# A change to a kernel

A Trainium2 kernel in raw Bass. Each change is traced through the code before it is run; then its result is given, and at the end why.

## The inputs

From the reference program:

~~~python
kernel_name = 'mk_gnn_preln_d4_gnn_r16_7fd9a1'
~~~

The reference program's inputs, by name, type and shape:

~~~text
x: float32 [6250, 256]
src: int32 [100000]
dst: int32 [100000]
edge_type_2: int32 [100000]
L0_gnn_W_in: float32 [256, 256]
L0_gnn_b_in: float32 [256]
L0_gnn_W_agg: float32 [3, 256, 256]
L0_gnn_W_self: float32 [3, 256, 256]
L0_gnn_b_hid: float32 [3, 256]
L0_gnn_W_out: float32 [256, 256]
L0_gnn_b_out: float32 [256]
L1_gnn_W: float32 [256, 256]
L1_gnn_att_src: float32 [8, 32]
L1_gnn_att_dst: float32 [8, 32]
L1_gnn_bias: float32 [256]
L1_gnn_gamma: float32 [256]
L1_gnn_beta: float32 [256]
L2_gnn_W0: float32 [256, 256]
L2_gnn_b0: float32 [256]
L2_gnn_g0: float32 [256]
L2_gnn_beta0: float32 [256]
L2_gnn_W1: float32 [256, 256]
L2_gnn_b1: float32 [256]
L2_gnn_g1: float32 [256]
L2_gnn_beta1: float32 [256]
L3_gnn_W_rel: float32 [2, 256, 256]
L3_gnn_b_rel: float32 [2, 256]
L3_gnn_W_ih: float32 [1024, 256]
L3_gnn_b_ih: float32 [1024]
L3_gnn_b_hh: float32 [1024]
L3_gnn_W1: float32 [128, 256]
L3_gnn_b1: float32 [128]
L3_gnn_W2: float32 [128, 128]
L3_gnn_b2: float32 [128]
L3_gnn_W3: float32 [256, 128]
L3_gnn_b3: float32 [256]
~~~

## The kernel

This version passes the check below. Parts that the changes do not touch are left out, as marked.

~~~python
from contextlib import ExitStack
import concourse.bass as bass
from concourse import mybir
F32 = mybir.dt.float32
F32R = mybir.dt.float32r
I32 = mybir.dt.int32
I16 = mybir.dt.int16
BF16 = mybir.dt.bfloat16
ALU = mybir.AluOpType
ACT = mybir.ActivationFunctionType
AX = mybir.AxisListType.X
P = 128
LN_EPS = 1e-5
SLOPE = 0.2
def build(nc, io, out):
    N, D = io["x"].shape
    E = io["src"].shape[0]
    HEADS, DH = io["L1_gnn_att_src"].shape
    T = -(-N // P)
    NP = T * P
    C = -(-E // P)
    STEPS = C + T - 1
# ... lines 23 to 28 stand in the diff
    K = T // B
    assert K * B == T
    GW = D + HEADS
    NODE = 14
    assert 2 * NP <= 1 << NODE
    LAST = N - (T - 1) * P
    H2 = D // 2
    Q = D // P
    DG = 8
    FOLD = P // DG
    J = NP // FOLD
    assert J * FOLD == NP
    C2 = C // 2
    assert C2 * 2 == C
    PAIR = 2 * P
    BLOCKS = NP // DG
    MEETS = C2 + BLOCKS - 1
    SB2 = -(-MEETS // P)
    ROWS3 = 3 * J
    assert MEETS <= ROWS3 <= SB2 * P
# ... lines 49 to 52 left out
    assert (C2 - 1) // PART <= MORE
    PARTS = BLOCKS + MORE
    AT_ONCE = 8
    KT = PARTS * DG // P
    assert KT * P == PARTS * DG
    GT = 7
    NG = T // GT
    assert NG * GT == T
    COLS = GT * P
    SIZES = [3, 2] * 9 + [3, 3]
    assert sum(SIZES) == KT
    NC = len(SIZES)
    SLABS = 4
    assert NC % SLABS == 0
    FIRST_OF = [sum(SIZES[:c]) for c in range(NC)]
    ctx = ExitStack()
    with ctx:
# ... lines 70 to 97 left out
        SPARE = T
        idx_rel = sb("idx_rel", [P, SB * P], I16)
# ... lines 100 to 102 left out
        READ, WROTE, WRITE, ROWS = range(4)
        TW = 4
        turn_row = sb("turn_row", [1, TURNS * TW], I16)
        step_row = sb("step_row", [1, STEPS], I16)
        left_row = sb("left_row", [1, 4 * T], I16)
        wbuf = sb("wbuf", [P, Q, 1152])
# ... lines 109 to 137 left out
        s_hT = sb("s_hT", [P, Q, P])
        s_u = sb("s_u", [P, 2, Q, P])
        with ExitStack() as scope:
# ... lines 141 to 149 left out
            with ExitStack() as early:
# ... lines 151 to 166 left out
                turn_tmp = sb("turn_tmp", [1, 4, TURNS + T + 1], scope=early)
# ... lines 168 to 200 left out
        with ExitStack() as scope:
            ring = sb("ring", [P, U, GW], scope=scope)
            onehot = sb("onehot", [P, 2 * U, P], scope=scope)
            onehot_t = sb("onehot_t", [P, HALF, P], scope=scope)
            idx_slot = sb("idx_slot", [P, 2 * U], I32, scope=scope)
# ... lines 206 to 214 left out
            hT = sb("hT", [P, B * Q, P], scope=scope)
            tbuf = sb("tbuf", [P, B, GW], scope=scope)
            xb = sb("xb", [P, B, D], scope=scope)
# ... lines 218 to 220 left out
        homes = [ring[:, 0:HALF, :], ring[:, HALF:U, :], tbuf[:, B - HALF:B, :],
# ... lines 222 to 226 left out
        BANK_T, BANK_P = 5, 6
        GB = HALF
# ... lines 229 to 253 left out
        W, R, NLOADS = {}, {}, {}
# ... lines 255 to 264 left out
        W1_AT = 4 * D
        w2 = onehot_t[:, 0, :]
        w3 = hT[:, 2 * Q:3 * Q, :].rearrange("p q c -> p (q c)")
        bias_at = [D + n for n in (0, 4 * Q, 8 * Q, 8 * Q + 1)]
        b_ih, b_hh, b_1, b_2 = (pbuf[:, a:a + n] for a, n in zip(bias_at, (4 * Q, 4 * Q, 1, 1)))
        NLOADS["fi"] += 7
        fi_sums, fi_state, fi_1, fi_2 = hbuf[:, 0, :], hbuf[:, 1, :], hbuf[:, 2, 0:P], hbuf[:, 3, 0:P]
        fi_i, fi_g, fi_o, fi_cell, fi_3 = (xb[:, n, :] for n in range(5))
        b_rel = pbuf[:, 4 * D:4 * D + 2 * Q]
# ... lines 274 to 280 left out
        def params(dma, ph):
            done = sem(ph + "_params")
            ws, rs = LOADS[ph]
            for name, ap in ws:
                n = ap.shape[1]
                dma(wbuf[:, :, W[ph, name]:W[ph, name] + n], ap.rearrange("(q p) n -> p q n", p=P)).then_inc(done, 16)
# ... lines 287 to 291 left out
        BEFORE = ["in", "l0", "l1", "ga", "s0"]
# ... lines 293 to 335 left out
        ONCE = {"dve_made": [("pads_set", 1), ("consts", 1), ("rec2", 1), ("rec_by_dst", 1), ("bound2", 1), ("last_rec2_read", 1), ("bound2_read", 1),
                             ("chunk_i2", 1), ("blocks", 1), ("to_rows", 1), ("rows2_f", 2), ("more_rows", 1), ("bound", 1), ("bound_read", 1),
                             ("chunk_i", 1), ("tile_i", 1), ("edge_f", 2), ("turn_row", 1), ("tables_done", 1), ("deg_out", 1), ("w_att", 2 * Q),
# ... lines 339 to 360 left out
        def by_groups(eng, group):
            with eng.Fori(0, NG // 2) as i:
# ... lines 363 to 369 left out
        GAT, FI = range(2)
        HALVES, FIRST, FINAL = STEPS // HALF, 2, 4
        GAT_TURNS = (HALVES - FIRST - FINAL) // 4
        assert FIRST + 4 * GAT_TURNS + FINAL == HALVES
# ... lines 374 to 385 left out
        for g in ("gat", "fi"):
            for r in range(HOMES):
                loads = 16 * -(-(HALVES - r) // HOMES)
# ... lines 389 to 391 left out
                else:
                    share(g, f"rows{r}", f"gathered_half{r}", loads * HALF)
            if g == "gat":
                for r in range(GT):
                    share("x", f"again{r}", f"stream{r}", 16 * 2)
                share("x", "more_again", "x_rows_more", 32 * 2)
        def by_halves(eng, half, tiles=None):
            def run(n0, count, at):
                got = tiles(n0, count) if tiles else None
                for m in range(count):
                    n = n0 + m
                    half(n, (at + m) % 4, *([got[m]] if tiles else []))
            run(0, FIRST, 0)
            with eng.Fori(0, GAT_TURNS) as i:
                run(i * 4 + FIRST, 4, FIRST)
            run(HALVES - FINAL, FINAL, HALVES - FINAL)
        TAIL = 3
        BY_TURNS = T - TAIL
        LAYERS = ["1", "2", "3"]
# ... lines 411 to 416 stand in the diff
                with eng.Fori(0, BY_TURNS) as m:
                    if regs:
                        eng.load(regs, left_row[0:1, bass.ds(m * 4 + first, len(regs))])
                    slot(m + TURNS, *([eng.snap(r, min_val=0, max_val=BY_TURNS if first else SPARE + n) for n, r in enumerate(regs)] if regs else [None, None]))
            with eng.Else():
                skip()
            for j in range(TAIL):
                slot(TURNS + BY_TURNS + j, BY_TURNS + j, BY_TURNS + j)
        def batches(eng, step):
            with eng.Fori(0, K - 1) as k:
                step(k, True)
            step(K - 1, False)
        BUILD = 24
        assert BUILD % AT_ONCE == 0 and BUILD % 6 == 0 and MEETS % 2 == 0 and (T - 1) * BUILD <= MEETS <= T * BUILD
        def by_meets(eng, turn):
            turn(0, BUILD)
            with eng.Fori(1, T - 1) as t:
                turn(t, BUILD)
            turn(T - 1, MEETS - (T - 1) * BUILD)
        @block.sync
        def _(sp):
            def rows(ap, k):
                return tiled(ap)[:, bass.ds(k * B, B), :]
            def tile_rows(ap, t):
                return tiled(ap)[:, bass.ds(t, 1), :]
# ... lines 442 to 472 left out
            to_regs = [sp.alloc_register(f"sp_to{n}") for n in range(AT_ONCE)]
# ... lines 474 to 476 left out
            def build(t, steps):
                for s in range(steps):
                    if s % AT_ONCE == 0:
                        count = min(AT_ONCE, steps - s)
                        sp.load(to_regs[0:count], to_i[0:1, bass.ds(t * BUILD + s, count)])
                    if s == 10 and not (isinstance(t, int) and t == T - 1):
# ... lines 483 to 490 left out
                    to = sp.snap(to_regs[s % AT_ONCE], min_val=0, max_val=PARTS + AT_ONCE - 1)
                    sp.dma_start(blocks_of[bass.ds(to, 1), :, :].rearrange("o p j -> p o j"),
# ... lines 493 to 503 left out
            def table_after(p, b):
                tiles, ph = (b + 1) * GT, BEFORE[p]
                sp.wait_ge(*ev(ph + "_tab0", 16 + 16 * ((tiles + 1) // 2)))
                sp.wait_ge(*ev(ph + "_tab1", 16 + 16 * (tiles // 2)))
                table_in(p, b)
            def slab_in(p, k, c, i=None):
# ... lines 510 to 512 left out
                cols = bass.ds((k if i is None else i + k) * COLS, COLS)
                sp.dma_start(slab[:, c % SLABS, 0:SIZES[c], :].bitcast(F32),
                             tiled(adj[0:PARTS * DG, :])[:, FIRST_OF[c]:FIRST_OF[c] + SIZES[c], cols]).then_inc(sem(f"slab{c % SLABS}"), 16)
            def dense(p):
# ... lines 517 to 526 left out
                with sp.Fori(0, NG - 2) as i:
# ... lines 528 to 559 left out
            sp.wait_ge(*ev("mm", U + STEPS))
# ... lines 561 to 569 left out
            slot_regs = [sp.alloc_register(f"sp_slot{n}") for n in range(2)]
            out_t = out[0:(T - 1) * P, :].rearrange("(t p) c -> p t c", p=P)
            def result(n, tile, where, at):
                sp.dma_start(rb[:, 0:1, :], tiled(res_end)[:, bass.ds(tile, 1), :]).then_inc(sem(where + "_res"), 16)
                sp.wait_ge(*ev(where + "_res", at))
                sp.sem_inc(sem("slot_res"), 1)
                sp.wait_ge(*ev("fi_y", n + 1))
                if isinstance(tile, int) and tile == T - 1:
                    sp.dma_start(out[(T - 1) * P:N, :], tbuf[0:LAST, 0, 0:D]).then_inc(sem(where + "_out"), 16)
                else:
                    sp.dma_start(out_t[:, bass.ds(tile, 1), :], tbuf[:, 0:1, 0:D]).then_inc(sem(where + "_out"), 16)
                sp.wait_ge(*ev(where + "_out", at))
                sp.sem_inc(sem("slot_out"), 1)
            sp.wait_ge(*ev("x3_all_out", 1))
            with sp.Fori(0, TURNS) as i:
                sp.load(slot_regs[0:1], turn_row[0:1, bass.ds(i * TW + ROWS, 1)])
                result(i, sp.snap(slot_regs[0], min_val=0, max_val=BY_TURNS), "turns", i * 16 + 16)
            def left_result(n, tile, *_):
                if isinstance(n, int):
                    result(n, tile, "turns", 16 * (n - BY_TURNS + 1))
                else:
                    result(n, tile, "left", n * 16 + 16 * (1 - TURNS))
# ... lines 592 to 594 left out
            more_slots(sp, slot_regs[0], left_result, no_results, slot_regs[0:1], 2)
        @block.gpsimd
        def _(pool):
            halves = [pool.alloc_register(f"pool_half{r}") for r in range(HOMES)]
# ... lines 599 to 608 left out
            for n, e in enumerate(sorted(set(sum((TILE_STORES[ph] for ph in AFTER), [])))):
                nc.gpsimd.dma_start(spare[n:n + 1, :], zrows[0:1, :]).then_inc(sem("tile_" + e), 16)
            pool.wait_ge(*ev("chunk_i2", 1))
            for s in range(SB2):
                nc.gpsimd.indirect_dma_start(
                    out=rows2[:, s, :], out_offset=None, in_=recs2,
                    in_offset=bass.IndirectOffsetOnAxis(ap=chunk_i[:, s:s + 1], axis=0)).then_inc(sem("rows2"), 16)
            pool.wait_ge(*ev("chunk_i", 1))
            for s in range(SB):
                nc.gpsimd.indirect_dma_start(
                    out=edge_rows[:, s, :], out_offset=None, in_=recs,
                    in_offset=bass.IndirectOffsetOnAxis(ap=chunk_i1[:, s:s + 1], axis=0)).then_inc(sem("edge_rows"), 16)
            def build(t, steps):
                for s in range(steps):
                    if not isinstance(t, int) or t * BUILD + s >= 4:
                        pool.wait_ge(*ev("degrees", t * BUILD + (s - 3)))
                    nc.gpsimd.tensor_tensor(ends_fold[:, s % 4, :], fold[:], ends_all[:, bass.ds(t * BUILD + s, 1)].broadcast_to([P, FOLD]),
# ... lines 626 to 628 left out
            def tile_rows(ap, t):
                return tiled(ap)[:, bass.ds(t, 1), :]
# ... lines 631 to 636 left out
            def more_rows_in(p):
                for e in range(2):
                    nc.gpsimd.indirect_dma_start(
                        out=X[:, T + e, :].bitcast(F32), out_offset=None, in_=tables[TABLE_OF[p]],
                        in_offset=bass.IndirectOffsetOnAxis(ap=idx_more[:, e:e + 1], axis=0)).then_inc(sem(x_more(p)), 16)
# ... lines 642 to 696 left out
            def gathers(g):
                tab = (gat_table, rel_table)[g]
                def gather(n, r):
                    pool.wait_ge(*ev("idx_ready", n + (HALVES * g + 1)))
                    pool.reg_add(halves[r], halves[r], 1)
                    for u in range(HALF):
                        to = homes[r][:, u, :] if g == GAT else homes[r][:, u, 0:D]
                        nc.gpsimd.indirect_dma_start(
                            out=to, out_offset=None, in_=tab,
                            in_offset=bass.IndirectOffsetOnAxis(ap=idx_slot[:, r * HALF + u:r * HALF + u + 1], axis=0)
# ... lines 707 to 721 left out
            for r in range(2):
                nc.gpsimd.dma_start(b_rel[:, r * Q:(r + 1) * Q], io["L3_gnn_b_rel"][r].rearrange("(q p) -> p q", p=P),
# ... lines 724 to 732 left out
            def messages(k):
                for j in range(GT):
# ... lines 735 to 740 left out
                    nc.gpsimd.dma_start(rel_tiles[:, :, bass.ds(t, 1), :].rearrange("p r o c -> p r (o c)"),
# ... lines 742 to 748 left out
            nc.gpsimd.dma_start(wbuf[:, :, W1_AT:W1_AT + H2], io["L3_gnn_W1"].rearrange("(q p) n -> p q n", p=P)).then_inc(done, 16)
            nc.gpsimd.dma_start(w2, io["L3_gnn_W2"]).then_inc(done, 16)
            nc.gpsimd.dma_start(w3, io["L3_gnn_W3"]).then_inc(done, 16)
            for to, of in ((b_ih, io["L3_gnn_b_ih"]), (b_hh, io["L3_gnn_b_hh"]), (b_1, io["L3_gnn_b1"]), (b_2, io["L3_gnn_b2"])):
# ... lines 753 to 758 left out
            gathers(FI)
            pool.wait_ge(*ev("idx_ready", sum((pool.snap(r) for r in halves[1:]), pool.snap(halves[0]))))
        @block.tensor
        def _(pe):
            regs = [pe.alloc_register(f"pe_tile{u}") for u in range(4 * HALF)]
            def cols(at, n):
                return lambda q: wbuf[:, q, at:at + n]
            def transposed(ps, src):
                for q in range(Q):
                    last = nc.tensor.transpose(ps[:, q * P:(q + 1) * P], src[:, q * P:(q + 1) * P], ident[:])
                return last
            def product(ps, n, w):
                for q in range(Q):
                    last = nc.tensor.matmul(ps[:, 0:n], s_hT[:, q, :], w(q), start=(q == 0), stop=(q == Q - 1))
# ... lines 773 to 789 left out
                def f(t):
                    pe.wait_ge(*ev(ph + "_h", t + 2))
                    pe.wait_ge(*ev(ph + "_own", t + 1))
                    transposed(PS2, src).then_inc(sem(ph + "_T"), 1)
                return f
            def rows_P(ph):
                def f(t):
                    pe.wait_ge(*ev(ph + "_hT", t + 2))
                    pe.wait_ge(*ev(ph + "_lo", t + 1))
                    product(PS1, D, cols(W[ph, "agg"], D)).then_inc(sem(ph + "_P1"), 1)
                    product(PS2, D, cols(W[ph, "self"], D)).then_inc(sem(ph + "_P2"), 1)
# ... lines 801 to 828 left out
            def s1_U(t):
                pe.wait_ge(*ev("s1_hT", t + 2))
                pe.wait_ge(*ev("s1_v0", t + 1))
                for r, ps in enumerate((PS1, PS2)):
                    at = W["s1", f"R{r}"]
                    for b in range(Q):
                        for q in range(Q):
                            last = nc.tensor.matmul(ps[:, b * P:(b + 1) * P], wbuf[:, q, at + b * P:at + (b + 1) * P], s_hT[:, q, :],
                                                    start=(q == 0), stop=(q == Q - 1))
                    last.then_inc(sem(f"s1_P{r + 1}"), 1)
            def s1_V(t):
                for r, ps in enumerate((PS1, PS2)):
                    at = W["s1", f"R{r}"]
                    pe.wait_ge(*ev("s1_u1", t + 2))
                    for q in range(Q):
                        last = nc.tensor.matmul(ps, s_u[:, r, q, :], wbuf[:, q, at:at + D], start=(q == 0), stop=(q == Q - 1))
# ... lines 845 to 848 left out
            def dense(p, k0, i, ph, tile, pace):
                at_row = {}
                if ph:
                    for j in range(GT):
                        for after, stage in STAGES[ph]:
                            at_row.setdefault(min(pace * j + after, KT - 1), []).append((stage, tile(j)[0]))
                for c in range(NC):
                    for u in range(SIZES[c]):
                        d = FIRST_OF[c] + u
                        for stage, t in at_row.get(d, ()):
                            stage(t)
# ... lines 860 to 874 left out
            def passes(p):
# ... lines 876 to 878 left out
                if ph == "l2":
                    pe.wait_ge(*ev("w_att", 2 * Q))
                with pe.Fori(0, NG // 2) as i:
                    dense(p, 1, i, ph, tiles_of(0, i), GT)
                    dense(p, 2, i, ph, tiles_of(1, i), GT)
            def final_tiles(ph):
                for j in range(GT):
                    for after, stage in STAGES[ph]:
                        stage(tiles_of(NG - 1)(j)[0])
# ... lines 888 to 929 left out
            def build(t, steps):
                stages = {8: in_T1, 10: in_P1, 14: in_T2, 16: in_P2}
                for s in range(steps):
                    n, static = t * BUILD + s, isinstance(t, int)
                    if s in stages:
                        stages[s](t)
# ... lines 936 to 944 left out
            def degrees(t, s):
                pe.wait_ge(*ev("ends_fold", t * BUILD + (s + 1)))
                pe.wait_ge(*ev("staged", t * BUILD + (s + 1)))
                static = isinstance(t, int)
# ... lines 949 to 971 left out
            def step_tiles(n, count):
                nc.tensor.load(regs[0:count * HALF], step_row[0:1, bass.ds(n * HALF, count * HALF)])
                return [regs[m * HALF:(m + 1) * HALF] for m in range(count)]
            def logits(n, tiles):
                pe.wait_ge(*ev("oh_t", n + 1))
                if not (isinstance(n, int) and n == 0):
                    pe.wait_ge(*ev("z_less", n))
                for v in range(HALF):
                    last = nc.tensor.matmul(ps_log[:, v, :], onehot_t[:, v, :],
                                            dst_tab[:, bass.ds(nc.tensor.snap(tiles[v], min_val=0, max_val=T - 1), 1), :].rearrange("p t h -> p (t h)"),
                                            start=True, stop=True)
                last.then_inc(sem("log_mm"), 1)
            def gat_half(n, r, tiles):
                ahead = not isinstance(n, int) or n + 2 < HALVES
# ... lines 986 to 992 left out
                if ahead:
                    logits(n + 2, tiles)
            for n in range(2):
                onehots_T(n, n)
                logits(n, step_tiles(n, 1)[0])
            by_halves(pe, gat_half, lambda n, count: step_tiles(n + 2, count) if not isinstance(n, int) or n + 2 + count <= HALVES else
                       step_tiles(n + 2, count - 2) + [None] * 2)
            for bank, (name, items, at) in enumerate((("bs", 1, lambda t, j: acc[:, bass.ds(t, 1), 0:D].rearrange("p t c -> p (t c)")),
                                                      ("bv", B, lambda t, j: hbuf[:, j, :]))):
                def sums(k):
                    for j in range(B):
                        pe.wait_ge(*ev(name + "_rows", k * items + (j + 1 if items > 1 else 1)))
                        first, final = (isinstance(k, int) and k == m and j == n for m, n in ((0, 0), (K - 1, B - 1)))
# ... lines 1006 to 1008 left out
                with pe.Fori(1, K - 1) as k:
# ... lines 1010 to 1015 left out
            def ga_P(k, j):
                pe.wait_ge(*ev("ga_hT", k * B + (FREE + j + 1)))
                pe.wait_ge(*ev("ga_own_next", k * B + (j + 1)))
                for q in range(Q):
                    last = nc.tensor.matmul(psum[:, 4 + j % BANKS, 0:D], hT[:, j * Q + q, :], wbuf[:, q, W["ga", "W0"]:W["ga", "W0"] + D],
                                            start=(q == 0), stop=(q == Q - 1))
                last.then_inc(sem("ga_P"), 1)
            pe.wait_ge(*ev("ga_params", 16 * NLOADS["ga"]))
            with pe.Fori(0, K) as k:
# ... lines 1025 to 1032 left out
            def slot_T(n):
                pe.wait_ge(*ev("fi_sums", n + 1))
                pe.wait_ge(*ev("slot_hT", n + 1))
                pe.wait_ge(*ev("slot_taken", 2 * n + 1 if isinstance(n, int) else n * 2 + 1))
                transposed(psum[:, BANK_T, :], fi_sums).then_inc(sem("slot_T"), 1)
            def gates_P(bank, gates, b, unit):
                def f(n, *_):
                    if b == 0:
                        pe.wait_ge(*ev("slot_hT", n + 2))
                        pe.wait_ge(*ev("slot_taken", n * 2 + 1))
                    at = gates[b // Q] * D + b % Q * P
                    for q in range(Q):
                        last = nc.tensor.matmul(psum[:, bank, b * P:(b + 1) * P], wbuf[:, q, at:at + P], hT[:, q, :],
                                                start=(q == 0), stop=(q == Q - 1))
                    if b == len(gates) * Q - 1:
                        last.then_inc(sem("slot_P"), 1)
                return f
            def layer_P(unit, pairs, cols_n):
                def f(n, *_):
                    if unit == "1":
                        pe.wait_ge(*ev("fi_state", n + 1))
                    pe.wait_ge(*ev("layer_taken", layer_count(n, unit)))
                    for q, (a, b) in enumerate(pairs):
# ... lines 1056 to 1069 stand in the diff
                        pe.wait_ge(*ev("onehot", i * U + (ONEHOTS[FI] + u + 1)))
                        pe.wait_ge(*ev("summed", i * U + (STEPS + u + 1)))
# ... lines 1072 to 1085 stand in the diff
                    for n, name in enumerate(["slot_T"] + ["slot_P"] * 2 + ["layer_P"] * len(LAYERS)):
# ... lines 1087 to 1100 stand in the diff
                def f(t):
                    act.wait_ge(*ev(f"{ph}_{name}", t + 2))
                    act.wait_ge(*ev(f"{ph}_{hT_free[0]}", t + hT_free[1]))
                    nc.scalar.copy(s_hT[:, :, :].rearrange("p q c -> p (q c)"), ps).then_inc(sem(f"{ph}_h{name}"), 1)
                return f
            def high(ph, ps, stored, parity, place):
                act.wait_ge(*ev(f"{ph}_tab{parity}", place * 16 + 16))
                nc.scalar.copy(s_tab[:, parity, 0:D], ps).then_inc(sem(ph + "_hi"), 1)
            for a, to in enumerate((edge_col, edge_key)):
                for h in range(2):
                    act.wait_ge(*ev("rows2_T", 2 * a + h + 1))
                    for f in range(0, SB2, 4):
                        n = min(4, SB2 - f)
                        last = nc.scalar.copy(to[:, h, f * P:(f + n) * P], psT[:, f:f + n, :].rearrange("p f c -> p (f c)"))
                    last.then_inc(sem("rows2_T_read"), 1)
            for a, to in enumerate((keep_all, ends_all)):
                act.wait_ge(*ev("all_rows", a + 1))
                last = nc.scalar.copy(to[:].rearrange("p (b j) -> p b j", b=3), psum[:, 0:3, 0:J])
                last.then_inc(sem("all_rows_read"), 1)
            for a, to in enumerate((idx_rel, node_loc)):
# ... lines 1121 to 1135 left out
            def key_squares(t, m):
                for s in range(2 * m, 2 * m + 2):
                    for h in range(2):
                        last = nc.scalar.activation(key_sq[:, m % 3, s % 2, h, :], iota_row[:], ACT.Square,
                                                    bias=edge_key[:, h, bass.ds(t * BUILD + s, 1)], scale=-1.0)
                last.then_inc(sem("key_sq"), 1)
            def build(t, steps):
                stages = {2: in_sd, 4: in_h, 5: taken_T("in", "T1", PS2_IN, ("P3", 1)), 8: taken_T("in", "T2", PS2_IN, ("P1", 2)), 9: in_hi}
                for m in range(steps // 2):
                    n, static = t * (BUILD // 2) + m, isinstance(t, int)
                    if m in stages:
                        stages[m](t)
# ... lines 1148 to 1197 left out
            def put_indices(n, r, g, idx):
                static = isinstance(n, int) and n < 4
                act.wait_ge(*ev("mm", U + STEPS * g if static else n * HALF + (U + STEPS * g - 3 * HALF)))
                nc.scalar.copy(idx_slot[:, r * HALF:(r + 1) * HALF], idx[:, bass.ds(n * HALF, HALF)]).then_inc(sem("idx_ready"), 1)
# ... lines 1202 to 1210 left out
            def gat_half(n, r):
                for ahead, f in ((3, lambda: put_indices(n + 3, (r + 3) % 4, GAT, idx_by_dst)), (2, lambda: take_onehots(n + 2)),
                                 (1, lambda: weights(n + 1, (r + 1) % 4))):
                    if not isinstance(n, int) or n + ahead < HALVES:
# ... lines 1215 to 1223 left out
            def squares(k):
                act.wait_ge(*ev("bv_dev", k + 1))
                for j in range(B):
                    if not isinstance(k, int):
# ... lines 1228 to 1230 left out
            with act.Fori(1, K) as k:
# ... lines 1232 to 1239 left out
            with act.Fori(0, K) as k:
# ... lines 1241 to 1246 left out
                for j in range(B):
                    act.wait_ge(*ev("ga_T", k * B + (j + 1)))
                    nc.scalar.copy(hT[:, j * Q:(j + 1) * Q, :].rearrange("p q c -> p (q c)"), psum[:, j % BANKS, 0:Q * P]).then_inc(sem("ga_hT"), 1)
# ... lines 1250 to 1279 left out
            def s1(tile, k0, i):
# ... lines 1281 to 1285 left out
                for j in range(GT):
# ... lines 1287 to 1291 left out
                    for r, ps in enumerate((PS1, PS2)):
                        act.wait_ge(*ev("s1_P2", t + 2))
                        act.wait_ge(*ev("s1_P4", t + 1))
                        for q in range(Q):
                            last = nc.scalar.activation(s_u[:, r, q, :], ps[:, q * P:(q + 1) * P], ACT.Relu, bias=b_rel[:, r * Q + q:r * Q + q + 1])
# ... lines 1297 to 1308 left out
            left = act.alloc_register("act_left")
            columns = iter(range(64))
            def slot_take_T(n, *_):
                act.wait_ge(*ev("slot_T", n + 1))
                nc.scalar.copy(hT[:, 0:Q, :].rearrange("p q c -> p (q c)"), psum[:, BANK_T, 0:Q * P]).then_inc(sem("slot_hT"), 1)
            def fi_tanh(n, *_):
                act.wait_ge(*ev("fi_cell", n + 1))
                nc.scalar.activation(fi_cell, fi_cell, ACT.Tanh).then_inc(sem("fi_tanh"), 1)
            def gates(unit, bank, kinds):
                def f(n, *_):
                    act.wait_ge(*ev("slot_P", n * 2 + (1 if unit == "ig" else 2)))
                    for b, (gate, func, to) in enumerate(kinds):
                        for m in range(Q):
                            last = nc.scalar.activation(to[:, m * P:(m + 1) * P], psum[:, bank, (b * Q + m) * P:(b * Q + m + 1) * P], func,
                                                        bias=b_ih[:, gate * Q + m:gate * Q + m + 1])
                    last.then_inc(sem("slot_taken"), 1)
                return f
            def layer(unit, to, b):
                def f(n, *_):
# ... lines 1328 to 1342 stand in the diff
                with act.Fori(1, TURNS // 2 - 1) as i:
                    turn(i * 2, 0)
# ... lines 1345 to 1373 stand in the diff
            once_n = [0]
            def once(ins):
                once_n[0] += 1
                then(ins, "dve_once", once_n[0])
            def shifted(to, of, bits, op=ALU.logical_shift_left):
                once(V.tensor_scalar(to, of, bits, None, op0=op))
            def copied(to, of):
                return V.tensor_scalar(to, of, 1.0, None, op0=ALU.mult)
            V.memset(zeros[:], 0.0)
            V.memset(edges[:, 0:2, :], NP - 1)
            V.memset(edges[:, 2, :], 0)
            V.memset(zrows, 0.0).then_inc(sem("pads_set"), 1)
            starts = iter(range(64, 192))
            for names, value in (([f"tile_{e}" for e in sorted(set(sum(TILE_EVENTS.values(), [])))], 1),
                                 (("sp_tab0", "sp_own_out0"), 16),
                                 (("slot_hT", "slot_taken", "slot_out", "layer_taken"), 1)):
                for e in names:
                    at = next(starts)
                    V.memset(carrier[:, at:at + 1], 0.0).then_inc(sem(e), value)
            V.memset(turn_row[:], 0)
            V.memset(block_row[:], 0.0)
            V.memset(ones[:], 1.0).then_inc(sem("mm"), U)
            V.memset(carrier[:, 5:6], 0.0).then_inc(sem("summed"), GB)
# ... lines 1397 to 1513 left out
            n = TURNS + BY_TURNS
# ... lines 1515 to 1517 left out
            once(V.tensor_scalar(come_t[:, 0:TURNS], tile_row[:, 0:STEPS].rearrange("p (t u) -> p t u", u=U)[:, :, 0],
                                 float(BY_TURNS), None, op0=ALU.min))
            once(V.tensor_tensor_scan(done_t[:, 1:n + 1], all_ones[0:1, 0:n], come_t, 0.0, op0=ALU.add, op1=ALU.min))
            same, read = tiles_same[:, 0:n], tiles_read[:, 0:n]
            once(V.tensor_tensor(same, done_t[:, 0:n], done_t[:, 1:n + 1], ALU.is_equal))
            once(V.tensor_scalar(read, done_t[:, 0:n], -1.0, float(SPARE), op0=ALU.mult, op1=ALU.add))
            once(V.tensor_tensor(read, read, same, ALU.mult))
            once(V.tensor_tensor(read, read, done_t[:, 0:n], ALU.add))
            once(V.tensor_tensor(same, same, read, ALU.add))
            left_of = left_row[0:1, 0:4 * BY_TURNS].rearrange("p (m e) -> p m e", e=4)
            turns_of = turn_row[0:1, :].rearrange("p (t e) -> p t e", e=TW)
            for e, (at, tiles) in enumerate(((READ, read), (WRITE, same), (ROWS, done_t[:, 0:n]))):
                once(V.tensor_copy(turns_of[:, :, at], tiles[:, 0:TURNS]))
                once(V.tensor_copy(left_of[:, :, e], tiles[:, TURNS:n]))
            once(V.tensor_copy(turns_of[:, 1:TURNS, WROTE], same[:, 0:TURNS - 1]))
            then(V.tensor_copy(left_row[0:1, 4 * T - 1:4 * T], done_t[:, TURNS:TURNS + 1]), "turn_row")
            dve.wait_ge(*ev("edge_T_read", 2))
            once(V.tensor_scalar(idx_by_dst[:], idx_rel[:], float(NP), float(-NP), op0=ALU.is_ge, op1=ALU.mult))
            once(V.tensor_tensor(idx_by_dst[:], idx_by_dst[:], idx_rel[:], ALU.add))
# ... lines 1537 to 1571 left out
            def hot_columns(t, s):
                n, static = t * BUILD + s, isinstance(t, int)
                if not static or n >= 4:
                    dve.wait_ge(*ev("meet_mm", t * BUILD + (s - 3)))
                for h in range(2):
                    V.tensor_scalar(hot_j[:, s % 4, h, :], iota_j[:], edge_col[:, h, bass.ds(n, 1)], None, op0=ALU.is_equal).then_inc(sem("hot_j"), 1)
            def build(t, steps):
                stages = {0: in_stats, 1: in_moments, 2: in_variance, 6: in_scale, 7: in_shift, 12: in_h0, 20: in_rows}
                for s in range(steps):
                    n, static = t * BUILD + s, isinstance(t, int)
                    if s in stages:
                        stages[s](t)
# ... lines 1584 to 1590 left out
                    V.scalar_tensor_tensor(out=staged[:, s % AT_ONCE, :], in0=staged[:, (s - 1) % AT_ONCE, :].bitcast(F32),
                                           scalar=keep_all[:, bass.ds(n, 1)], in1=psum[:, s % 4, 0:J],
# ... lines 1593 to 1610 left out
            def mean_and_own(p, tile, k0, i, j):
# ... lines 1612 to 1616 left out
                V.scalar_tensor_tensor(out=g_x[:, j, :], in0=g_x[:, j, :], scalar=rdeg[:, bass.ds(t, 1)],
# ... lines 1618 to 1645 left out
            for a, name in enumerate(("att_src", "att_dst")):
                for q in range(Q):
                    once(V.tensor_tensor(s_xn[:], wbuf[:, q, wg:wg + D], row("l2", name), ALU.mult))
                    then(V.tensor_reduce(wbuf[:, q, wg + D + a * HEADS:wg + D + (a + 1) * HEADS], heads(s_xn[:]),
                                         axis=AX, op=ALU.add), "w_att", a * Q + q + 1)
            def l2(tile, k0, i):
                sums(2, tile, k0, i)
                mean_and_own(2, tile, k0, i, 0)
                for j in range(GT):
# ... lines 1655 to 1668 left out
                    at = bass.ds(t, 1)
# ... lines 1670 to 1684 left out
            def make_onehots(step, u):
                V.tensor_tensor(onehot[:, u:u + HALF, :], iota_row[:].unsqueeze(1).broadcast_to([P, HALF, P]),
                                node_loc[:, bass.ds(step, HALF)].unsqueeze(2).broadcast_to([P, HALF, P]),
                                ALU.is_equal).then_inc(sem("onehot"), HALF)
            def add_sums(step, g, bank, tile, w, wait=True):
                if wait:
                    dve.wait_ge(*ev("mm", step + (U + STEPS * g + 1)))
                dve.wait_ge(*ev("summed", step + (GB + STEPS * g)))
                a = acc[:, bass.ds(V.snap(tile, min_val=0, max_val=T - 1), 1), 0:w].rearrange("p t c -> p (t c)")
                V.tensor_tensor(a, a, psum[:, bank, 0:w], ALU.add).then_inc(sem("summed"), 1)
            def step_tiles(n, count):
                V.load(regs[0:count * HALF], step_row[0:1, bass.ds(n * HALF, count * HALF)])
                return [regs[m * HALF:(m + 1) * HALF] for m in range(count)]
            def gat_logits(n, r):
                if not isinstance(n, int) or n > 0:
# ... lines 1700 to 1706 left out
            def gat_half(n, r, tiles):
                first = isinstance(n, int) and n == 0
                dve.wait_ge(*ev("edge_w", n + 1))
                if not first:
                    dve.wait_ge(*ev("mm", n * HALF + U))
                for v in range(HALF):
                    if not first:
                        add_sums((n - 1) * HALF + v, GAT, v, tiles[v], GW, wait=False)
                    V.tensor_tensor(heads(homes[r][:, v, 0:D]), heads(homes[r][:, v, 0:D]),
                                    homes[r][:, v, D:GW].unsqueeze(2).broadcast_to([P, HEADS, DH]), ALU.mult).then_inc(sem("msg"), 1)
                if not isinstance(n, int) or n + 1 < HALVES:
                    gat_logits(n + 1, (r + 1) % 4)
                if not isinstance(n, int) or n + 3 < HALVES:
# ... lines 1720 to 1724 left out
            def last_tiles(n, count):
                if isinstance(n, int) and n == 0:
                    return [None] + step_tiles(0, count - 1)
                return step_tiles(n - 1, count)
            by_halves(dve, gat_half, last_tiles)
            for v, tile in enumerate(step_tiles(HALVES - 1, 1)[0]):
                add_sums((HALVES - 1) * HALF + v, GAT, v, tile, GW)
            dve.wait_ge(*ev("summed", GB + STEPS))
# ... lines 1733 to 1742 left out
            with dve.Fori(0, K) as k:
                t = bass.ds(k * B, B)
# ... lines 1745 to 1754 left out
            def deviations(k):
                t = bass.ds(k * B, B)
                if not isinstance(k, int):
# ... lines 1758 to 1760 left out
            with dve.Fori(1, K) as k:
# ... lines 1762 to 1769 left out
            def ga_x2(k, j):
                n = k * B + (j + 1)
                then(V.tensor_tensor(xb[:, j, :], acc[:, bass.ds(k * B + j, 1), 0:D].rearrange("p t c -> p (t c)"), bn_a[:], ALU.mult),
# ... lines 1773 to 1851 left out
            by_groups(dve, s1)
            dve.wait_ge(*ev("fi_params", 16 * NLOADS["fi"]))
            V.tensor_tensor(b_ih, b_ih, b_hh, ALU.add).then_inc(sem("fi_bias"), 1)
            summed_at = [None]
            columns = iter(range(16, 64))
            def fi_take_sums(n, r, w):
                dve.wait_ge(*ev("summed", summed_at[0]))
                copied(fi_sums, acc[:, bass.ds(r, 1), 0:D].rearrange("p t c -> p (t c)")).then_inc(sem("fi_sums"), 1)
            def fi_cells(n, r, w):
                dve.wait_ge(*ev("slot_taken", n * 2 + 2))
                V.tensor_tensor(fi_cell, fi_i, fi_g, ALU.mult).then_inc(sem("fi_cell"), 1)
            def fi_states(n, r, w):
                dve.wait_ge(*ev("fi_tanh", n + 1))
                dve.wait_ge(*ev("slot_taken", n * 2 + 3))
                V.tensor_tensor(fi_state, fi_o, fi_cell, ALU.mult).then_inc(sem("fi_state"), 1)
            def fi_result(n, r, w):
                dve.wait_ge(*ev("layer_P", layer_count(n, "3")))
                dve.wait_ge(*ev("slot_out", n + 1))
                V.tensor_tensor(fi_3, psum[:, BANK_LAYERS, 0:D], row("fi", "b3"), ALU.add).then_inc(sem("layer_taken"), 1)
# ... lines 1871 to 1908 stand in the diff
    import numpy as _np
    import concourse.bacc as _bacc
    from concourse import mybir as _mybir
    from concourse.bass_utils import run_bass_kernel_spmd as _run
    nc = _bacc.Bacc("TRN2", target_bir_lowering=False, num_devices=1)
    arrays, io = {}, {}
    for name, value in inputs.items():
        a = _np.asarray(value)
        if name in _TRANSPOSED:
            a = a.swapaxes(-1, -2)
        a = _np.ascontiguousarray(a)
        arrays["in_" + name] = a
        io[name] = nc.dram_tensor("in_" + name, a.shape, _mybir.dt.from_np(a.dtype), kind="ExternalInput").ap()
    out = nc.dram_tensor("out_x", inputs["x"].shape, _mybir.dt.float32, kind="ExternalOutput").ap()
    build(nc, io, out)
    return _run(nc, [arrays], core_ids=[0]).results[0]["out_x"]
~~~

## The check

Each version is built for the chip and then run in the instruction-level simulator with its race detector on. The run must end, and the outputs must be finite and agree with the reference within bounds. A version can fail by a data race, a semaphore race, a deadlock, NaN or inf, wrong values, a read of memory that it has not written, or a refusal by the build. The simulator fills memory that was never written with NaN and refuses most reads of bytes that still belong to an earlier tile. The race detector takes semaphore waits and drains, with what follows from them, as order. Queue order serves between TensorE's matmuls and transposes, except in the row-tile case below; on another engine it does not order a compute instruction's write after an earlier compute instruction's read, whatever the distance. It also counts as data races, when nothing orders them, two engines on one PSUM bank and 32-partition quadrant, reads included; two matmuls from different row tiles of one tiling mode into one bank and quadrant; and two Pool instructions in which different Q7 cores both read or both write the same 16 partitions, the cores being counted from each operand's start partition. A wait on an engine's compute instruction covers its earlier compute instructions. Most reads of SBUF or PSUM bytes last written under another tensor's name are refused, padding included.

## Change 1, to the kernel above

~~~diff
--- before.py
+++ after.py
@@ -23,6 +23,7 @@
     U = 10
     HALF = U // 2
     TURNS = STEPS // U
+    assert TURNS % 2 == 1
     assert TURNS * U == STEPS
     SB = -(-(STEPS + HALF) // P)
     B = 7
@@ -411,6 +412,17 @@
         BANK_LAYERS = 7
         def layer_count(n, unit):
             return n * len(LAYERS) + (LAYERS.index(unit) + 1)
+        def at_unit(stages, i, u):
+            for at, stage in stages:
+                behind, unit = divmod(at, U)
+                n = i - behind if behind else i
+                if unit == u and not (isinstance(n, int) and not 0 <= n < TURNS):
+                    yield n, stage
+        def after_turns(stages, *args):
+            for i in range(TURNS, TURNS + 3):
+                for u in range(U):
+                    for n, stage in at_unit([s for s in stages if s[0] // U], i, u):
+                        stage(n, *args)
         def more_slots(eng, reg, slot, skip, regs=None, first=0):
             eng.load([reg], left_row[0:1, 4 * T - 1:4 * T])
             with eng.If(eng.snap(reg) < BY_TURNS):
@@ -1056,14 +1068,12 @@
                         last = nc.tensor.matmul(psum[:, BANK_LAYERS, 0:cols_n], a, b, start=(q == 0), stop=(q == len(pairs) - 1))
                     last.then_inc(sem("layer_P"), 1)
                 return f
-            def edge_pass(front, back):
+            def edge_pass(stages):
                 pe.wait_ge(*ev("fi_params", 16 * NLOADS["fi"]))
-                def turn(i, lag, r0):
+                def turn(i, r0):
                     for u in range(U):
-                        if u in front:
-                            front[u](i)
-                        if lag > 0 and u in back:
-                            back[u](i - 1)
+                        for n, stage in at_unit(stages, i, u):
+                            stage(n)
                         r, v = r0 + u // HALF, u % HALF
                         if r < 2 or v == 0:
                             pe.wait_ge(*ev(home(FI, r, v), landed(i * 2 + u // HALF, r)))
@@ -1072,14 +1082,13 @@
                         nc.tensor.matmul(psum[:, u % GB, 0:D], onehot[:, u, :], homes[r][:, v, 0:D],
                                          start=True, stop=True).then_inc(sem("mm"), 1)
                 for i in range(2):
-                    turn(i, i, 2 * i)
+                    turn(i, 2 * i)
                 with pe.Fori(1, TURNS // 2) as i:
-                    turn(i * 2, 1, 0)
-                    turn(i * 2 + 1, 1, 2)
+                    turn(i * 2, 0)
+                    turn(i * 2 + 1, 2)
                 for i in range(TURNS // 2 * 2, TURNS):
-                    turn(i, 1, i % 2 * 2)
-                for u in sorted(back):
-                    back[u](TURNS - 1)
+                    turn(i, i % 2 * 2)
+                after_turns(stages)
                 def skip():
                     pe.wait_ge(*ev("layer_taken", 1 + layer_count(TURNS - 1, LAYERS[-1])))
                     pe.wait_ge(*ev("slot_taken", 1 + 2 * TURNS))
@@ -1087,14 +1096,13 @@
                         nc.tensor.matmul(psum[:, 7, 511 - n:512 - n], ident[:], ident[:, 0:1], start=True,
                                          stop=True).then_inc(sem(name), BY_TURNS)
                 def all_of(n, *tiles):
-                    for stage in (front, back):
-                        for u in sorted(stage):
-                            stage[u](n)
+                    for at, stage in stages:
+                        stage(n)
                 more_slots(pe, regs[0], all_of, skip)
-            edge_pass({1: slot_T} | {3 + b: gates_P(BANK_P, (0, 2), b, "ig") for b in range(2 * Q)}
-                      | {3 + 2 * Q + b: gates_P(BANK_T, (3,), b, "o") for b in range(Q)},
-                      {4: layer_P("1", [(wbuf[:, q, W1_AT:W1_AT + H2], fi_state[:, q * P:(q + 1) * P]) for q in range(Q)], P),
-                       6: layer_P("2", [(w2, fi_1)], P), 8: layer_P("3", [(fi_2, w3)], D)})
+            edge_pass([(4, slot_T)] + [(6 + b, gates_P(BANK_P, (0, 2), b, "ig")) for b in range(2 * Q)]
+                      + [(U + b, gates_P(BANK_T, (3,), b, "o")) for b in range(Q)]
+                      + [(U + 5, layer_P("1", [(wbuf[:, q, W1_AT:W1_AT + H2], fi_state[:, q * P:(q + 1) * P]) for q in range(Q)], P)),
+                         (U + 8, layer_P("2", [(w2, fi_1)], P)), (2 * U + 2, layer_P("3", [(fi_2, w3)], D))])
         @block.scalar
         def _(act):
             def taken_T(ph, name, ps, hT_free):
@@ -1328,15 +1336,15 @@
                     act.wait_ge(*ev("layer_P", layer_count(n, unit)))
                     nc.scalar.activation(to, psum[:, BANK_LAYERS, 0:P], ACT.Relu, bias=b).then_inc(sem("layer_taken"), 1)
                 return f
-            def edge_pass(idx, slot, counts):
+            def edge_pass(idx, stages, counts):
                 for n in range(4):
                     put_indices(n, n, FI, idx)
                 def turn(i, at):
-                    for h in range(2):
-                        for behind, f in slot[h]:
-                            if not isinstance(i, int) or i >= behind:
-                                f(i - behind)
-                        if not isinstance(i, int) or 2 * i + 4 + h < HALVES:
+                    for u in range(U):
+                        for n, stage in at_unit(stages, i, u):
+                            stage(n)
+                        h = u // HALF
+                        if u % HALF == HALF - 1 and (not isinstance(i, int) or 2 * i + 4 + h < HALVES):
                             put_indices(i * 2 + (4 + h), at + h, FI, idx)
                 for i in range(2):
                     turn(i, i % 2 * 2)
@@ -1345,29 +1353,25 @@
                     turn(i * 2 + 1, 2)
                 for i in range(TURNS // 2 * 2 - 2, TURNS):
                     turn(i, i % 2 * 2)
-                for behind, f in slot[0] + slot[1]:
-                    if behind:
-                        f(TURNS - behind)
+                after_turns(stages)
                 def skip():
                     act.wait_ge(*ev("layer_taken", 1 + layer_count(TURNS - 1, LAYERS[-1])))
                     for name, times in counts:
                         at = next(columns)
                         nc.scalar.copy(act_carrier[:, at:at + 1], part[:]).then_inc(sem(name), BY_TURNS * times)
                 def all_of(n, *tiles):
-                    for now in range(2):
-                        for behind, f in slot[0] + slot[1]:
-                            if behind == now:
-                                f(n)
+                    for at, stage in stages:
+                        stage(n)
                 more_slots(act, left, all_of, skip)
-            edge_pass(idx_rel, ([(1, fi_tanh), (0, slot_take_T)],
-                                [(1, layer("1", fi_1, b_1)), (0, gates("ig", BANK_P, ((0, ACT.Sigmoid, fi_i), (2, ACT.Tanh, fi_g)))),
-                                 (1, layer("2", fi_2, b_2)), (0, gates("o", BANK_T, ((3, ACT.Sigmoid, fi_o),)))]),
+            edge_pass(idx_rel, [(HALF, slot_take_T), (U, gates("ig", BANK_P, ((0, ACT.Sigmoid, fi_i), (2, ACT.Tanh, fi_g)))),
+                                (U + 1, gates("o", BANK_T, ((3, ACT.Sigmoid, fi_o),))), (U + 2, fi_tanh),
+                                (U + HALF + 1, layer("1", fi_1, b_1)), (U + HALF + 3, layer("2", fi_2, b_2))],
                       (("fi_tanh", 1), ("slot_hT", 1), ("slot_taken", 2), ("layer_taken", 2)))
         @block.vector
         def _(dve):
             V = nc.vector
             regs = [dve.alloc_register(f"dve_tile{u}") for u in range(4 * HALF)]
-            slot_regs = [dve.alloc_register(f"dve_slot{n}") for n in range(2)]
+            slot_regs = [dve.alloc_register(f"dve_slot{n}") for n in range(TW + 1)]
             def then(ins, name, value=1):
                 ins.then_inc(sem(name), 1)
                 dve.wait_ge(*ev(name, value))
@@ -1871,38 +1875,37 @@
                 dve.wait_ge(*ev("layer_taken", 1 + layer_count(n, "3")))
                 dve.wait_ge(*ev("slot_res", n + 1))
                 V.tensor_tensor(tbuf[:, 0, 0:D], fi_3, rb[:, 0, :], ALU.add).then_inc(sem("fi_y"), 1)
-            def edge_pass(front, back, counts):
+            def edge_pass(stages, counts):
                 make_onehots(0, 0)
                 dve.wait_ge(*ev("acc_zero", 2))
-                def turn(i, last):
-                    tiles = step_tiles(i * 2, 2)
-                    V.load(slot_regs, turn_row[0:1, bass.ds(i * TW + READ, 2)])
+                def turns(i, count):
+                    tiles = step_tiles(i * 2, 2 * count)
+                    V.load(slot_regs[0:(count - 1) * TW + 1], turn_row[0:1, bass.ds(i * TW + READ, (count - 1) * TW + 1)])
+                    for m in range(count):
+                        turn(i + m, tiles[2 * m] + tiles[2 * m + 1], slot_regs[m * TW])
+                def turn(i, tiles, read):
                     for u in range(U):
-                        if u in front:
+                        for n, stage in at_unit(stages, i, u):
                             summed_at[0] = i * U + (GB + STEPS * FI + u)
-                            front[u](i, V.snap(slot_regs[0], min_val=0, max_val=SPARE), None)
-                        if last and u in back:
-                            back[u](i - 1, None, None)
+                            stage(n, V.snap(read, min_val=0, max_val=SPARE), None)
                         if u % HALF == 0:
                             make_onehots(i * U + (u + HALF), (u + HALF) % U)
-                        add_sums(i * U + u, FI, u % GB, (tiles[0] + tiles[1])[u], D)
-                turn(0, False)
-                with dve.Fori(1, TURNS) as i:
-                    turn(i, True)
+                        add_sums(i * U + u, FI, u % GB, tiles[u], D)
+                turns(0, 1)
+                with dve.Fori(0, TURNS // 2) as i:
+                    turns(i * 2 + 1, 2)
                 dve.wait_ge(*ev("summed", GB + STEPS * GATHERS))
                 summed_at[0] = GB + STEPS * GATHERS
-                for u in sorted(back):
-                    back[u](TURNS - 1, None, None)
+                after_turns(stages, None, None)
                 def skip():
                     for name, times in counts:
                         at = next(columns)
                         V.memset(carrier[:, at:at + 1], 0.0).then_inc(sem(name), BY_TURNS * times)
                 def all_of(n, *tiles):
-                    for stage in (front, back):
-                        for u in sorted(stage):
-                            stage[u](n, *tiles)
+                    for at, stage in stages:
+                        stage(n, *tiles)
                 more_slots(V, regs[0], all_of, skip, regs[1:3])
-            edge_pass({0: fi_take_sums}, {0: fi_cells, 2: fi_states, 9: fi_result},
+            edge_pass([(0, fi_take_sums), (U + 1, fi_cells), (U + 4, fi_states), (2 * U + 4, fi_result)],
                       tuple((name, 1) for name in ("fi_sums", "fi_cell", "fi_state", "fi_y", "layer_taken")))
 _TRANSPOSED = ("L2_gnn_W0", "L2_gnn_W1", "L3_gnn_W_rel", "L3_gnn_W_ih", "L3_gnn_W1", "L3_gnn_W2", "L3_gnn_W3")
 def kernel(**inputs):
~~~

### Trace

1. The hunks in order.
 - Asserts that TURNS is odd.
 - Adds `at_unit(stages, i, u)`, which gives each stage a flat position and runs it for turn i minus `at // U`, and `after_turns`, which drains three extra turns.
 - PE `edge_pass`: slot_T at 4, ig gates at 6 to 9, o gates at 10 and 11, layers at 15, 18 and 22. Banks 5, 6 and 7; semaphores slot_T, slot_P, layer_P.
 - ACT `edge_pass`: take_T at 5, gates at 10 and 11, tanh at 12, layers at 16 and 18. Buffers hT, fi_i/g/o, fi_cell, fi_1, fi_2.
 - `slot_regs` on DVE grows to TW+1 = 5.
 - DVE `edge_pass`: fi_take_sums at 0, fi_cells at 11, fi_states at 14, fi_result at 24. The loop is now one static turn, then `Fori(0, TURNS // 2)` with two turns a trip. Buffers fi_sums, fi_state, fi_3, rb, tbuf.

2. Sizes. `wbuf` is 1152 wide and holds `W1_AT = 4 * D` plus H2 = D/2, which fits D = 256, so Q = 2. The PE positions above follow: 6..9 for b in range(4), U and U+1 for the o gates. Every position lies below 3U, and `after_turns` covers TURNS..TURNS+2.

3. Registers. `step_tiles(i * 2, 2 * count)` with count = 2 loads 4*HALF = 20 registers; DVE `regs` has 4*HALF = 20. The turn_row load takes (2-1)*4+1 = 5 values, for `slot_regs[0]` and `slot_regs[4]`, both READ entries. With i = TURNS-2 the last element is (TURNS-1)*TW, inside the row. Static turn 0 plus 2*(TURNS//2) turns makes TURNS for odd TURNS. This closes.

4. Does PE still get bank 5 free? `slot_T(n)` waits slot_taken 2n+1. The counter starts at 1 and gains two a turn, so both gate reads of n-1 are done. `gates_P` for o waits slot_hT n+2, also with a start of 1, so take_T(n) has read the bank first. This closes.

5. hT: take_T(n) overwrites what o gates(n-1) read at PE turn n, units 0 and 1. `act.wait_ge(*ev("slot_T", n + 1))` waits on PE turn n, unit 4, which covers those earlier matmuls. This closes.

6. fi_i: can ig gates(n) overwrite it before fi_cells(n-1) reads it at DVE turn n, unit 1? PE's mm at unit k waits `STEPS + u + 1` on a summed counter based at GB + STEPS, so it needs the add of unit k-5. The last ig product at unit 9 follows mm 8, which needed add 3 of turn n, later on DVE than fi_cells(n-1). This closes. fi_sums: take_sums(n) at turn n, unit 0 follows the add of the previous unit 9, which waited for its mm, later than slot_T(n-1). This closes too.

7. Negative turns. `at_unit` uses
 `n = i - behind if behind else i` and `not (isinstance(n, int) and not 0 <= n < TURNS)`.
 The filter acts only on Python ints. A loop expression always yields the stage, so each Fori must start at a turn no smaller than the largest `behind`.
 - PE: largest behind is 2 (layer 3). The loop is `Fori(1, TURNS // 2)` with turn i*2, lowest 2, so n = 0. Turns 0 and 1 are static and filtered. This closes.
 - ACT: largest behind is 1, and the loop starts at turn 2. This closes.
 - DVE: largest behind is 2 (fi_result at 2U+4 = 24). Only turn 0 is static. The first trip is `turns(i * 2 + 1, 2)` with i = 0, so turn 1 runs with an expression, and n = 1 - 2 = -1. It is not an int, so fi_result is yielded for n = -1.

8. Following fi_result(-1) at DVE turn 1, unit 4, after fi_states(0):
 - `dve.wait_ge(*ev("layer_P", layer_count(n, "3")))`: -3 + 3 = 0, no layer product required.
 - `slot_out` needs 0; it passes.
 - `V.tensor_tensor(fi_3, psum[:, BANK_LAYERS, 0:D], ...)` reads bank 7 and increments layer_taken.
 - Then layer_taken needs 1 + 0 = 1, already met by the carrier memset's initial 1, while this instruction makes it at least 2. The wait therefore does not cover the write of fi_3.
 - `slot_res` needs 0; it passes.
 - `V.tensor_tensor(tbuf[:, 0, 0:D], fi_3, rb[:, 0, :], ALU.add)` reads fi_3 and rb, writes tbuf and increments fi_y.

9. Does anything else order these accesses? fi_3 is written and read by two consecutive DVE instructions, with only satisfied waits between. The Trainium skill's Vector page states that DRAIN does not make a same-engine read after write safe, so this is an unordered pair on every schedule. rb: SP's `result(0)` loads `rb[:, 0:1, :]` by DMA, and the slot_res wait at 0 does not order DVE's read with it. tbuf: SP's wait for fi_y 1 can be met by the phantom result, so the output DMA may read tbuf beside the genuine fi_result(0).

10. Bank 7: PE layer1(0) at turn 1, unit 5 waits fi_state 1 and layer_taken 1. The first comes from fi_states(0), issued just before fi_result(-1); the second holds from the start. The matmul is not ordered with DVE's bank 7 read. The Trainium skill's PSUM page calls two engines on one bank and quadrant at once a collision.

11. The extra count persists. PE layer2(0) waits layer_taken 2, which either ACT layer1(0) or the phantom DVE increment can meet; fi_1 may then be read before ACT writes it. That is a semaphore race with another data race behind it. `after_turns` adds fi_result(TURNS-2) and (TURNS-1), giving TURNS+1 results in all, so nothing corrects the count.

12. Could the build or memory state refuse first? The phantom call indexes nothing by n, so no address goes out of range. Earlier writers of bank 7 and rb, and the body of `ev`, are in omitted lines; no refusal can be established from the printed ones. Additional increments only release waits, so a hang is unlikely.

13. Weighing. The phantom fi_result(-1) is certain. Its fi_3 pair is met at once, with rb and PE's bank 7 write close by. The ambiguous layer_taken wait comes later, and wrong values later still. The forecast is a data race in DVE turn 1.

Verdict before the run: it fails with a data race (chance of passing: 4 in 100).

### Result

The version failed with a data race.

~~~text
RaceCondition: Single-core race (core 0)
READ(xb) without proper synchronization with prior op WRITE(xb) which is DVE instruction #9609, but this READ is only synchronized with DVE instructions through #9606.
Prior Instruction I-24724 : DVE TensorTensor wait:S[slot_out]>=R[DVE_tmp_24600] out=[dt.float32@xb_set+1024:[[1792, 128], [1, 256]]] in=[dt.float32@psum_set+3584:[[4096, 128], [1, 256]], dt.float32@pbuf_set:[[1536, 128], [1, 256]]] op=AluOpType.add  update:S[layer_taken]++1
Current Instruction I-24729 : DVE TensorTensor wait:S[slot_res]>=R[DVE_tmp_24600] out=[dt.float32@tbuf_set:[[1848, 128], [1, 256]]] in=[dt.float32@xb_set+1024:[[1792, 128], [1, 256]], dt.float32@rb_set:[[1792, 128], [1, 256]]] op=AluOpType.add  update:S[fi_y]++1
~~~

## Trying a fix

Steps 7 to 9 found it: `fi_result(-1)`, its `layer_taken` wait already met, writes `fi_3` in `xb` (I-24724, #9609), and I-24729 reads it synchronized only through #9606. Turns 1 and 2 must be static, so that the filter drops the phantom result and the loop starts at turn 3.

~~~diff
--- before.py
+++ after.py
@@ -1893,5 +1893,6 @@
                         add_sums(i * U + u, FI, u % GB, tiles[u], D)
                 turns(0, 1)
-                with dve.Fori(0, TURNS // 2) as i:
+                turns(1, 2)
+                with dve.Fori(1, TURNS // 2) as i:
                     turns(i * 2 + 1, 2)
                 dve.wait_ge(*ev("summed", GB + STEPS * GATHERS))
~~~

The static pair handles turns 1 and 2, and the loop handles 3 to TURNS - 1, so every turn still runs once. Each `fi_result` now has n of at least 0, and `layer_taken` 3n + 4 is reached only by its own write of `fi_3`. The registers stay at 20 and 5. What remains is a second race in the shifted stages, or trouble from omitted lines. The printed waits for `fi_cell`, `fi_state`, bank 7 and `tbuf` all hold, so a pass is likely. Chance of passing: 88 in 100.

The patched version passed the check.

The pass confirms that the static pair removes the phantom result and that the shifted stages satisfy the simulator. It does not separate the two patched lines, and the version was not run on a chip. Only turn 1 had to be static for the filter to drop the phantom result; turn 2 has n = 0 there and is static because the patch takes turns in pairs. The patch cures the fault and adds no wait. It keeps every shifted stage and gives up only code size, with two more turns unrolled. PE's and ACT's printed loops already begin at turn 2 and need no mending.

## Why change 1 failed

The deciding rule comes from `at_unit`: its filter drops a negative turn only when n is a Python int, so a runtime loop has to start at a turn no smaller than the largest `behind` on its engine. Before the change DVE's largest lag was one turn, and `turn(0, False)` with `Fori(1, TURNS)` met that.

A chip would be harmed. The Trainium skill's Vector page says DRAIN does not protect a same-engine read after write. By the code, the extra `fi_y` lets SP's store of `tbuf` start without waiting for the genuine result, and the extra `layer_taken` can release PE's layer products early.

The trace in hindsight. The forecast was right. Step 7 decided it by comparing each loop's first turn with the largest `behind`; step 8 followed the phantom to the `layer_taken` wait, and step 9 named the pair that the message reports. The rb, tbuf, bank 7 and later `layer_taken` faults of steps 9 to 11 were not reached, since the first race stopped the check; the patched version emits no result for n = -1 and so has none of them. Its pass also bears out, for the simulator, the register, bank 5, hT and `fi_i` closings of steps 3 to 6. Step 12 rested partly on the omitted body of `ev` and on omitted earlier writers.

To carry over. When pipeline stages are delayed by whole turns and a guard filters only Python ints, compare the first turn of each engine's runtime loop with the largest delay on that engine. A stage emitted for a negative turn can have wait thresholds that initial increments already meet, and its own increments shift the later counts.
